# A change to a kernel

A Trainium2 kernel in raw Bass. Each change is traced through the code before it is run; then its result is given, and at the end why.

## The inputs

From the reference program:

~~~python
kernel_name = 'mk_seq_postln_d1_jaxref_r4_4be0c8'
_drawn_inputs = setup_inputs
def setup_inputs(seed: int=0):
    np.random.seed(seed)
    _w = jnp.asarray
    def _L0_attn_setup():
        import jax, jax.numpy as jnp
        import numpy as np
        D_MODEL = 256
        NHEAD = 16
        WIN = 128
        key = jax.random.key(seed)
        k0, k1, k2 = jax.random.split(key, 3)
        B, S = (4, 1024)
        x = jax.random.normal(k0, (B, S, D_MODEL), dtype=jnp.float32)
        Wqkv = jax.random.normal(k1, (D_MODEL, 3 * D_MODEL), dtype=jnp.float32) * 0.02
        bqkv = jnp.zeros((3 * D_MODEL,), dtype=jnp.float32)
        Wout = jax.random.normal(k2, (D_MODEL, D_MODEL), dtype=jnp.float32) * 0.02
        bout = jnp.zeros((D_MODEL,), dtype=jnp.float32)
        return {'x': x, 'Wqkv': Wqkv, 'bqkv': bqkv, 'Wout': Wout, 'bout': bout}
    _L0_attn_in = _L0_attn_setup()
    def _L0_ffn_setup():
        import jax, jax.numpy as jnp
        import numpy as np
        EPS = 1e-05
        def _quantize(W):
            gamma = jnp.mean(jnp.abs(W))
            return jnp.clip(jnp.round(W / (gamma + EPS)), -1.0, 1.0)
        key = jax.random.key(seed)
        k_x, k_w1, k_b1, k_w2, k_b2 = jax.random.split(key, 5)
        n_embd = 256
        d_ff = 4 * n_embd
        B, S = (4, 1024)
        bound1 = 1.0 / np.sqrt(n_embd)
        bound2 = 1.0 / np.sqrt(d_ff)
        x = jax.random.normal(k_x, (B, S, n_embd), dtype=jnp.float32)
        W1 = jax.random.uniform(k_w1, (d_ff, n_embd), jnp.float32, -bound1, bound1)
        b1 = jax.random.uniform(k_b1, (d_ff,), jnp.float32, -bound1, bound1)
        W2 = jax.random.uniform(k_w2, (n_embd, d_ff), jnp.float32, -bound2, bound2)
        b2 = jax.random.uniform(k_b2, (n_embd,), jnp.float32, -bound2, bound2)
        return {'x': x, 'W1': W1, 'b1': b1, 'W2': W2, 'b2': b2}
    _L0_ffn_in = _L0_ffn_setup()
    _d = {'L0_attn_x': _L0_attn_in['x'], 'L0_attn_Wqkv': _L0_attn_in['Wqkv'], 'L0_attn_bqkv': _L0_attn_in['bqkv'], 'L0_attn_Wout': _L0_attn_in['Wout'], 'L0_attn_bout': _L0_attn_in['bout'], 'L0_ffn_W1': _L0_ffn_in['W1'], 'L0_ffn_b1': _L0_ffn_in['b1'], 'L0_ffn_W2': _L0_ffn_in['W2'], 'L0_ffn_b2': _L0_ffn_in['b2']}
    _x0 = _d['L0_attn_x']
    _d['L0_attn_x'] = jax.random.normal(jax.random.fold_in(jax.random.key(seed), 1), (16, 512, 256), dtype=_x0.dtype)
    del _x0
    return _d
def setup_inputs(seed=0):
    import zlib
    import numpy as np
    out = dict(_drawn_inputs(seed))
    spreads = {'L0_attn_bqkv': (0.0, 0.1), 'L0_attn_bout': (0.0, 0.1)}
    factors = {'L0_attn_Wqkv': 8.0, 'L0_ffn_b1': 21.92, 'L0_ffn_b2': 64.0}
    for name, (base, spread) in spreads.items():
        noise = np.random.default_rng([zlib.crc32(name.encode()), seed]).standard_normal(out[name].shape)
        drawn = base * np.exp(spread * noise) if base else spread * noise
        out[name] = jnp.asarray(drawn.astype(out[name].dtype))
    for name, factor in factors.items():
        out[name] = (out[name] * factor).astype(out[name].dtype)
    return out
~~~

## The kernel

This version passes the check below. Parts that the changes do not touch are left out, as marked.

~~~python
from contextlib import ExitStack
import concourse.bass as bass
from concourse import mybir
F32 = mybir.dt.float32
F32R = mybir.dt.float32r
ALU = mybir.AluOpType
ACT = mybir.ActivationFunctionType
P = 128
B, S, D = 16, 512, 256
H, DH, W = 16, 16, 128
FF = 1024
NB = S // W
KC = D // P
FC = FF // P
QUADS = H // 4
TB = S // P
# ... lines 17 to 45 stand in the diff
def banks():
    out, n = {}, 0
    for v in range(QUADS):
        for step in SIDE[v]:
            if name_of(step) in USES_BANK:
                out[(v, step)] = n % N_SHARED
# ... lines 52 to 58 stand in the diff
        total = sum(COST.get(name_of(s), (0, 0))[0] for s in SIDE[v])
        units = [((i + SCORES_AT[0]) / UNITS * total * SCORES_AT[1], "scores", i) for i in range(UNITS)]
        units += [((i + MAXIMA_AT[0]) / UNITS * total * MAXIMA_AT[1], "max", i) for i in range(UNITS)]
        units.sort()
        at, slot = 0, []
        for s in SIDE[v]:
            cost, places = COST.get(name_of(s), (0, 0))
            slot.append([(int((pos - at) / cost * places), kind, i)
                         for pos, kind, i in units if cost and at <= pos < at + cost])
            at += cost
        out.append(slot)
# ... lines 70 to 75 stand in the diff
    return 0 <= at < B, 1 <= at <= B, 0 <= at + 1 < B, 0 <= at + 2 < B
def row_of(v, step, at):
    attn, post, nxt, nxt2 = stages(at)
    name = name_of(step)
    if name in POST:
        return (-1, None) if post else None
    if name in ("qk", "vp"):
        return (1, None) if nxt else None
# ... lines 84 to 89 stand in the diff
            return (0, v + 1) if attn else None
        return (1, 0) if nxt else None
    if v == 0:
        return (-1, 3) if post else None
    return (0, v - 1) if attn else None
def max_quad(v, at):
    attn, _, nxt, _ = stages(at)
    if v < 2:
        return (0, v + 2) if attn else None
    return (1, v - 2) if nxt else None
def dve_order(v):
    out, late, maxima = [], [], 0
# ... lines 102 to 104 left out
    for step, woven in zip(SIDE[v], WOVEN[v]):
        while late and (any(name_of(s) == NEEDS.get(name_of(step)) for _, s in late)
                        or name_of(step) in USES_BANK and len(late) >= N_SHARED):
            out.append(("side", late.pop(0)[1]))
        for _, kind, i in woven:
            if kind == "max":
# ... lines 111 to 117 stand in the diff
    return out
def steps(step):
    for row in range(-2, B + 1):
        step(row, row)
def postln_layer(nc, xT, x, wqkv, bqk, bv, wout, bout, w1T, b1, w2T, b2, out):
    ctx = ExitStack()
    with ctx:
        def sb(name, shape, dt=F32):
            return ctx.enter_context(nc.sbuf_tensor(name, shape, dt))
        def sem(name):
            return ctx.enter_context(nc.semaphore(name))
        WQKV = [sb("wqkv_hi", [P, KC, 3 * D], F32R), sb("wqkv_lo", [P, KC, 3 * D], F32R)]
# ... lines 130 to 136 stand in the diff
        BOUT = sb("bout_rep", [P, D])
        B2 = sb("b2_rep", [P, D])
        IDN = sb("identity", [P, P])
# ... lines 140 to 144 left out
        SQ = sb("q_stack", [P, 8, S], F32R)
        SK = [sb("k_stack_top", [P, 8, S], F32R), sb("k_stack_bottom", [P, 8, S], F32R)]
        VN = sb("v_next", [P, TB, D])
# ... lines 148 to 155 stand in the diff
        X1 = sb("x1", [P, TB, D])
        HID = [sb("hid_hi", [P, FC, S // 2], F32R), sb("hid_lo", [P, FC, S // 2], F32R)]
        RMAX = sb("rmax", [P, 4, NB])
        NMW = sb("neg_max", [P, 72])
        NM = NMW[:, 0:8 * NB].rearrange("p (a g n) -> p a g n", a=2, g=4)
        NMT = sb("neg_maxT", [8 * NB, W], F32R)
        ST = sb("ln_stats", [P, TB, 6])
        MV1 = sb("ln1_mv", [P, TB, 2])
        MV2 = sb("ln2_mv", [P, TB, 2])
        VE = sb("var_eps", [P, TB])
        HALF = sb("minus_half", [P, TB])
        RS1 = sb("ln1_rstd", [P, TB])
        NEG1 = sb("ln1_neg_mean", [P, TB])
        NMR1 = sb("ln1_neg_mean_rstd", [P, TB])
# ... lines 170 to 174 left out
        PST = [bank("st_a"), bank("st_b")]
        PMX = [bank(f"mx{i}") for i in range(N_MAX)]
        PG = [bank(f"shared{n}") for n in range(N_SHARED)]
        FLAT = "p c n -> p (c n)"
        PRF = PR[:, 1].rearrange("p g w -> p (g w)")
# ... lines 180 to 189 stand in the diff
        s_w1 = sem("w1_in")
# ... lines 191 to 193 left out
        s_const = sem("constants")
        s_blank = sem("blank_constants")
# ... lines 196 to 202 stand in the diff
        s_wsplit_h = sem("weights_hi")
        s_wsplit_l = sem("weights_lo")
# ... lines 205 to 216 left out
        s_mxr = sem("max_read")
        s_nmh = sem("neg_max_hi")
        s_nm = sem("neg_max_done")
        s_nmtf = sem("neg_maxT_full")
        s_nmt = sem("neg_maxT_done")
        s_nmin = [sem(f"neg_max_in{v}") for v in range(4)]
        s_stf = sem("scores_full")
        s_exp = sem("exp_done")
# ... lines 225 to 234 stand in the diff
        s_xrb = sem("x_residual_biased")
        s_opf = sem("out_proj_full")
        s_y = sem("y_done")
        s_st1 = sem("ln1_stats_done")
# ... lines 239 to 251 stand in the diff
        s_z = sem("z_done")
        s_st2 = sem("ln2_stats_done")
# ... lines 254 to 260 stand in the diff
            sp.dma_start(WQRAW, wqkv.rearrange("(c p) n -> p c n", p=P)).then_inc(s_wq, 16)
            sp.dma_start(BQK[:, :], bqk).then_inc(s_small, 16)
            sp.dma_start(BV[:, :], bv).then_inc(s_small, 16)
            def more_weights():
                for k in range(2):
                    sp.dma_start(W1RAW[k], w1T[P * k:P * k + P]).then_inc(s_w1, 16)
# ... lines 267 to 273 stand in the diff
                c, ih = v // 2, v % 2
                sp.wait_ge(s_qkh, 4 * r + 2 * c + 2)
                sp.wait_ge(s_qkl, 4 * r + 2 * c + 2)
                if first and v == 0:
                    sp.wait_ge(s_ones, 32)
                if not first:
                    sp.wait_ge(s_stf, 12 * (4 * r - 4 + v) + 12)
                if not (first and v < 2):
                    sp.wait_ge(s_mxf, 12 * (4 * r + v - 2) + 12)
# ... lines 283 to 288 left out
            def step(b, at):
                attn, post, nxt, nxt2 = stages(at)
                if nxt2:
                    if at != -2:
                        sp.wait_ge(s_xl, b + 2)
                    sp.dma_start(XRAW[:, :, :], xT[b + 2:b + 3].rearrange("a (c p) t -> p (a c) t", p=P)) \
                        .then_inc(s_x, 16)
                if at == -2:
                    more_weights()
                    sp.wait_ge(s_const, CONSTANTS)
# ... lines 299 to 308 stand in the diff
                    if v > 0 and nxt:
                        stack(b + 1, v - 1, at == -1)
# ... lines 311 to 320 stand in the diff
                    if q is not None:
                        r, vq = b + q[0], q[1]
                        sp.wait_ge(s_nmt, 4 * r + vq + 1)
                        if at is None or 4 * (at + q[0]) + vq > 1:
                            sp.wait_ge(s_stf, 12 * (4 * r + vq - 1))
# ... lines 326 to 339 stand in the diff
            pe.wait_ge(s_wsplit_h, 1)
            pe.wait_ge(s_wsplit_l, 1)
            def weight_totals():
                pe.wait_ge(s_abs, 3)
                pe.matmul(PMX[0][:, 0:2], ONES, ABS[:, 0:2], start=True, stop=False)
                pe.matmul(PMX[0][:, 0:1], ONES, ABS[:, 2:3], start=False, stop=True).then_inc(s_gam, 1)
                pe.wait_ge(s_thr, 1)
            reader = [None] * N_SHARED
# ... lines 348 to 352 left out
            def scores(b, v, i, at):
# ... lines 354 to 362 left out
                for m in BLOCKS[u]:
                    _, _, q0, n = PCOL[m]
                    col = n * (m == 0)
                    mm = pe.matmul(PST[i % 2][:, col:col + n], SK[c][:, hd, W * m:W * m + W],
                                   SQ[:, hd, q0:q0 + n], start=True, stop=True)
                mm.then_inc(s_stf, 1)
            def max_scores(r, v, i, first):
                g, u = i // 3, i % 3
                c, hd = v // 2, 4 * (v % 2) + g
                rows = slice(0, 112)
                if i == 0:
# ... lines 374 to 389 stand in the diff
                name = name_of(step)
                r = b + dr
                first = at is not None and at + dr == 0
                G, n = None, BANK.get((v, step))
                if n is not None:
                    G = PG[n] if name == "pvb" else bank_free(n, b)
                if name == "pva" or name == "pvb":
# ... lines 397 to 400 left out
                    for m in ((0, 1) if name == "pva" else (2, 3)):
                        col, pitch, q0, width = PCOL[m]
                        for g in range(4):
                            lo = col + pitch * (g % 2)
                            mm = pe.matmul(G[32 * g:32 * g + 32, q0:q0 + width], VAUG[:, vq, m, g, :],
                                           PR[:, vq % 2, g // 2, lo:lo + width], start=(m == 0), stop=(m == 3),
                                           skip_group_check=True)
# ... lines 408 to 425 stand in the diff
                        pe.wait_ge(s_xh, 2 * r + 2)
                        pe.wait_ge(s_xl, r + 1)
                    cols = slice(P * j, P * j + P)
# ... lines 429 to 431 left out
                elif name == "vp":
                    i = step[1]
                    for t in (2 * i, 2 * i + 1):
                        mm = split3(G[:, D * (t % 2):D * (t % 2) + D],
                                    lambda a, kc: XT[a][:, kc, P * t:P * t + P],
# ... lines 437 to 498 stand in the diff
                                               W2Q[:, f, :], start=(f == 0 and a == 0),
                                               stop=(f == FC - 1 and a == 1))
                    mm.then_inc(s_f2f, 1)
                    reader[n] = (s_z, 2, hf + 1, dr)
            def step(b, at):
                attn = stages(at)[0]
# ... lines 505 to 519 left out
                        def passed():
                            units(places[0] + 1)
# ... lines 522 to 531 left out
        def _(act):
            act.wait_ge(s_wq, 16)
            act.activation(WQKV[0][:, :, :], WQRAW, ACT.Identity).then_inc(s_wsplit_h, 1)
            def weight_sums(i):
# ... lines 536 to 540 left out
                else:
                    act.wait_ge(s_w2, 16)
# ... lines 543 to 552 stand in the diff
                if i == 0 and not (at == 0 and v < 2):
                    act.wait_ge(s_pvf, q - 1)
                if at == 0 and v == 1 and i == 0:
                    act.wait_ge(s_wsplit_l, 3)
                    act.wait_ge(s_quant, 2)
                first, n = ((0, 384), (768, 384), (1536, 512))[u]
                lo = first + n * (g % 2)
                act.wait_ge(s_stf, 12 * q + i + 1)
                act.activation(PR[:, v % 2, g // 2, lo:lo + n], PST[i % 2][:, 0:n], ACT.Exp, scale=SCALE) \
                    .then_inc(s_exp, 1)
            def side_work(v, step, b, dr, vq, at):
                name = name_of(step)
                r = b + dr
                first = at is not None and at + dr == 0
                n = BANK.get((v, step))
                G = PG[n] if n is not None else None
# ... lines 569 to 585 left out
                elif name == "vp":
# ... lines 587 to 590 left out
                    act.activation(VN[:, 2 * i:2 * i + 2, :].rearrange("p t d -> p (t d)"), G[:, :],
                                   ACT.Identity).then_inc(s_v, 1)
                elif name == "nmt":
                    q = 4 * r + vq
# ... lines 595 to 622 stand in the diff
                    act.wait_ge(s_opf, 2 * r + 2)
                    act.activation(X1T[0][:, i, :], G[:, :], ACT.Identity).then_inc(s_x1h, 1)
# ... lines 625 to 634 stand in the diff
                    if at == -1 and v == 0:
                        weight_sums(0)
                    for k, (step, woven) in enumerate(zip(SIDE[v], WOVEN[v])):
# ... lines 638 to 648 stand in the diff
        def _(dve):
            dve.memset(VAUG[:, :, :, :, :], 1.0).then_inc(s_const, 1)
            dve.memset(NMW[:, :], 0.0).then_inc(s_const, 1)
            dve.memset(SQ[:, :, :].bitcast(F32), 1.0).then_inc(s_const, 1)
            dve.wait_ge(s_wsplit_h, 1)
# ... lines 654 to 664 stand in the diff
                    .then_inc(s_dconst, 1)
                dve.wait_ge(s_dconst, 1)
                dve.tensor_scalar(THR[:, 2:4], THR[:, 0:2], -0.5, None, ALU.mult).then_inc(s_dconst, 1)
                dve.wait_ge(s_dconst, 2)
                dve.tensor_scalar(THR[:, 0:2], THR[:, 0:2], 0.5, None, ALU.mult).then_inc(s_thr, 1)
# ... lines 670 to 701 left out
            def side_work(v, step, b, dr, vq, at):
# ... lines 703 to 706 left out
                G = PG[n] if n is not None else None
                if step == ("xs", 1) and first:
                    dve.wait_ge(s_xh, 2)
                    dve.tensor_tensor(XT[1][:, :, :], XRAW[:, :, :], XT[0][:, :, :].bitcast(F32),
                                      ALU.subtract).then_inc(s_xl, 1)
                elif name == "qk":
                    j = step[1]
                    dve.wait_ge(s_qkh, 4 * r + j + 1)
# ... lines 715 to 738 stand in the diff
                    i = step[1]
# ... lines 740 to 742 left out
                    dve.tensor_tensor(y, G[:, :].rearrange("p (t d) -> p t d", t=2), y, ALU.add) \
                        .then_inc(s_y, 1)
# ... lines 745 to 764 stand in the diff
                    dve.tensor_tensor(X1T[1][:, i, :], G[:, :], X1T[0][:, i, :].bitcast(F32), ALU.subtract) \
                        .then_inc(s_x1l, 1)
                elif name == "f1":
# ... lines 768 to 775 stand in the diff
                    dve.wait_ge(s_x1b, r + 1)
                    z = X1[:, 2 * hf:2 * hf + 2, :]
                    dve.tensor_tensor(z, G[:, :].rearrange("p (t d) -> p t d", t=2), z, ALU.add) \
                        .then_inc(s_z, 1)
                elif name == "ln2":
                    t, hf = step[1], step[1] // 2
                    dve.wait_ge(s_mv1, 4 * r + 4)
# ... lines 783 to 816 left out
        def _(pool):
# ... lines 818 to 820 left out
            pool.affine_select(out=IDN[:, :], in_=IDN[:, :], compare_op=ALU.not_equal, fill=1.0, base=0,
                               pattern=[[-1, P]], channel_multiplier=1).then_inc(s_const, 1)
            pool.affine_select(out=BAND[:, 0:W], in_=BAND[:, 0:W], compare_op=ALU.is_ge, fill=MASKED, base=0,
                               pattern=[[1, W]], channel_multiplier=-1).then_inc(s_const, 1)
            pool.affine_select(out=BAND[:, 2 * W:3 * W], in_=BAND[:, 2 * W:3 * W], compare_op=ALU.is_ge,
                               fill=MASKED, base=0, pattern=[[-1, W]], channel_multiplier=1) \
# ... lines 827 to 833 stand in the diff
            def mask(b, v, g):
# ... lines 835 to 841 left out
                for pr_after, n in ((inner[:, :, 2 * W:3 * W], 4), (outer[:, :, 3 * W:4 * W], 2)):
                    last = pool.affine_select(out=pr_after, in_=pr_after, compare_op=ALU.is_ge, fill=0.0, base=0,
                                              pattern=[[0, n], [-1, W]], channel_multiplier=1)
                last.then_inc(s_mask, 1)
            def v_in_place(r, v, first):
# ... lines 847 to 853 stand in the diff
                name = name_of(step)
                r = b + dr
                first = at is not None and at + dr == 0
                if step == ("xs", 1) and not first:
                    pool.wait_ge(s_xh, 2 * r + 2)
                    pool.tensor_tensor(XT[1][:, :, :], XRAW[:, :, :], XT[0][:, :, :].bitcast(F32),
                                       ALU.subtract).then_inc(s_xl, 1)
                elif name == "xr":
                    pool.wait_ge(s_xr, 16 * r + 16)
                    if first:
# ... lines 864 to 878 stand in the diff
                                       ALU.add).then_inc(s_x1b, 1)
                elif name == "ln2" and step[1] % 2 == 1:
                    hf = step[1] // 2
# ... lines 882 to 888 stand in the diff
                    pool.wait_ge(s_rs2, 2 * r + hf + 1)
                    for t in (2 * hf, 2 * hf + 1):
                        pool.tensor_scalar(X1[:, t, :], X1[:, t, :], MV2[:, t, 0:1], RS2[:, t:t + 1],
                                           ALU.subtract, ALU.mult).then_inc(s_o, 1)
            def step(b, at):
                attn = stages(at)[0]
# ... lines 895 to 938 left out
~~~

## The check

Each version is built for the chip and then run in the instruction-level simulator with its race detector on. The run must end, and the outputs must be finite and agree with the reference within bounds. A version can fail by a data race, a semaphore race, a deadlock, NaN or inf, wrong values, a read of memory that it has not written, or a refusal by the build. The simulator fills memory that was never written with NaN and refuses most reads of bytes that still belong to an earlier tile.

## Change 1, to the kernel above

~~~diff
--- before.py
+++ after.py
@@ -17,29 +17,28 @@
 EPS = 1e-5
 SCALE = 1.0 / 16.0
 MASKED = -1e30
-CONSTANTS = 11
+CONSTANTS = 10
 PCOL = {1: (0, 384, 0, 384), 2: (768, 384, 128, 384), 3: (1536, 512, 256, 256), 0: (1792, 512, 0, 256)}
 PW = 2560
 SIDE = [
-    [("qk", 0), "nmt", "pva", "pvb", ("vp", 0), "ut", ("vp", 1), ("ot", 0), ("ot", 1), ("qk", 1), ("op", 0),
-     ("op", 1)],
-    [("ln1", 0), ("ln1", 1), ("ln1", 2), ("qk", 2), "nmt", ("ln1", 3), "pva", "pvb", ("x1", 0), ("x1", 1),
-     ("x1", 2), ("x1", 3), "ut", ("x1t", 0), ("x1t", 1), ("qk", 3), ("f1", 0, 0)],
-    [("f1", 0, 1), ("xs", 0), "nmt", ("f1", 0, 2), ("xs", 1), ("f1", 0, 3), "pva", "pvb", ("f2", 0), "ut",
-     ("f1", 1, 0)],
-    [("f1", 1, 1), "nmt", "xr", ("ln2", 0), ("ln2", 1), ("f1", 1, 2), ("f1", 1, 3), "pva", "pvb",
-     ("f2", 1), "ut", ("ln2", 2), ("ln2", 3)],
+    [("qk", 0), "nmt", "pva", "pvb", ("vp", 0), ("ot", 0), ("qk", 1), ("vp", 1), ("od", 1), ("ot", 1), ("op", 0),
+     ("ln1", 0), ("ln1", 1), ("op", 1)],
+    [("ln1", 2), ("ln1", 3), ("qk", 2), "nmt", "pva", "pvb", ("x1", 0), ("x1", 1), ("x1", 2), ("x1", 3), ("qk", 3),
+     ("x1t", 0), ("x1t", 1), ("f1", 0, 0)],
+    [("f1", 0, 1), ("xs", 0), "nmt", ("f1", 0, 2), ("xs", 1), ("f1", 0, 3), "pva", "pvb", ("f2", 0), ("f1", 1, 0)],
+    [("od", 0), ("f1", 1, 1), "nmt", "xr", ("ln2", 0), ("ln2", 1), ("f1", 1, 2), ("f1", 1, 3), "pva", "pvb",
+     ("f2", 1), ("ln2", 2), ("ln2", 3)],
 ]
-COST = {"qk": (3072, 6), "vp": (3072, 12), "op": (3072, 12), "ut": (1024, 4), "ot": (1024, 4), "x1t": (1024, 4),
-        "nmt": (256, 1), "f1": (2560, 10), "f2": (8192, 32), "pva": (2200, 1), "pvb": (2200, 1)}
+COST = {"qk": (3072, 6), "vp": (3072, 12), "op": (3072, 12), "x1t": (1024, 4),
+        "nmt": (256, 1), "f1": (2048, 8), "f2": (8192, 32), "pva": (2200, 1), "pvb": (2200, 1)}
 UNITS = 12
 BLOCKS = ((1,), (2,), (3, 0))
 N_MAX = 3
 SCORES_AT = (0.72, 0.92)
 MAXIMA_AT = (0.36, 0.96)
-LAG = {"ln1": 1, "ln2": 1, "qk": 1, "ot": 1, "x1t": 0, "f1": 0, "op": 1, "ut": 0, "f2": 1}
+LAG = {"ln1": 0, "ln2": 1, "qk": 1, "od": 0, "ot": 1, "x1t": 0, "f1": 0, "op": 0, "f2": 1}
 N_SHARED = 6 - N_MAX
-USES_BANK = {"pva", "ut", "qk", "ot", "op", "vp", "x1t", "f1", "f2", "nmt"}
+USES_BANK = {"pva", "qk", "op", "vp", "x1t", "f1", "f2"}
 POST = {"ot", "op", "ln1", "x1", "x1t", "f1", "f2", "ln2"}
 def name_of(step):
     return step if isinstance(step, str) else step[0]
@@ -52,7 +51,7 @@
                 n += 1
         out[(v, "pvb")] = out[(v, "pva")]
     return out
-NEEDS = {"ot": "ut", "op": "ot", "f1": "x1t", "f2": "f1"}
+NEEDS = {"ot": "od", "op": "ot", "f1": "x1t", "f2": "f1"}
 def weave():
     out = []
     for v in range(QUADS):
@@ -70,6 +69,21 @@
     return out
 BANK = banks()
 WOVEN = weave()
+def units_before(v, step, kind):
+    return sum(k == kind for woven in WOVEN[v][:SIDE[v].index(step)] for _, k, _ in woven)
+NMT_AT = [units_before(v, "nmt", "max") for v in range(QUADS)]
+assert max(NMT_AT) < UNITS
+def ffn_steps_in_u():
+    out, n, last = [], 0, 0
+    for v in range(QUADS):
+        for step in SIDE[v]:
+            if name_of(step) == "f1":
+                n += 1
+                last = n if step[2] % 2 == 0 else last
+            if step == "pvb":
+                out.append(last)
+    return out
+U_FFN = ffn_steps_in_u()
 def stages(at):
     if at is None:
         return True, True, True, True
@@ -84,6 +98,10 @@
     if name == "xs":
         return (2, None) if nxt2 else None
     if name == "xr":
+        return (0, None) if attn else None
+    if name == "od":
+        if v == 0:
+            return (-1, None) if post else None
         return (0, None) if attn else None
     if name == "nmt":
         if v < 3:
@@ -111,7 +129,7 @@
                 out.append(("max", i))
                 maxima += 1
                 due(maxima)
-        after = late[-1][0] + 1 if late and name_of(late[-1][1]) == name_of(step) in ("ln1", "ln2") else 0
+        after = late[-1][0] + 1 if late and name_of(late[-1][1]) == name_of(step) == "ln2" else 0
         late.append((max(maxima + LAG.get(name_of(step), 0), after), step))
         due(maxima)
     due(UNITS + 100)
@@ -130,7 +148,7 @@
         WOUT = [sb("wout_hi", [P, KC, D], F32R), sb("wout_lo", [P, KC, D], F32R)]
         W1Q = sb("w1q", [P, KC, FF], F32R)
         W2Q = sb("w2q", [P, FC, D], F32R)
-        B1 = sb("b1_rows", [P, FF], F32R)
+        B1C = sb("b1_cols", [P, FC])
         ONES2 = sb("ones_rows", [P, P], F32R)
         BQK = sb("bqk", [P, 4])
         BV = sb("bv_cols", [P, KC])
@@ -148,8 +166,9 @@
         VAUG = sb("v_aug", [P, QUADS, TB, 4, 32])
         PR = sb("probs", [P, 2, 2, PW])
         U = sb("u", [P, S])
-        RC = sb("recip", [P, TB * 4])
-        ON = sb("o_norm", [P, TB, D])
+        OC = sb("o_cols", [P, KC, S])
+        SC = sb("sums_cols", [P, S])
+        H32 = sb("hidden", [P, S])
         OT = [sb("oT_x1T_hi", [P, KC, S], F32R), sb("oT_x1T_lo", [P, KC, S], F32R)]
         X1T = OT
         Y = sb("y", [P, TB, D])
@@ -180,10 +199,9 @@
         HALF_W = KC * FF // 2
         WQRAW = PRF[:, 0:KC * 3 * D].rearrange("p (c n) -> p c n", c=KC)
         WORAW = PRF[:, KC * 3 * D:KC * 4 * D].rearrange("p (c n) -> p c n", c=KC)
-        W1RAW = [X1[:, :, :].rearrange(FLAT), ON[:, :, :].rearrange(FLAT)]
+        W1RAW = [X1[:, :, :].rearrange(FLAT), OC[:, :, :].rearrange(FLAT)]
         W2AT = KC * 4 * D
         W2RAW = [PRF[:, W2AT + HALF_W * k:W2AT + HALF_W * (k + 1)] for k in range(2)]
-        B1R = PRF[0:1, W2AT + 2 * HALF_W:W2AT + 2 * HALF_W + FF]
         QTMP = X1T[0][:, :, :].rearrange(FLAT)
         QUANTISED = [(1, 0), (1, 1), (0, 1), (0, 0)]
         s_wq = sem("wqkv_in")
@@ -196,7 +214,6 @@
         s_dconst = sem("threshold_steps")
         s_wo = sem("wout_b1_in")
         s_b2 = sem("bout_b2_in")
-        s_b1 = sem("b1_lo_in")
         s_abs = sem("abs_sums_done")
         s_gam = sem("abs_totals_full")
         s_thr = sem("thresholds_done")
@@ -225,10 +242,9 @@
         s_mask = sem("mask_done")
         s_pvf = sem("pv_full")
         s_u = sem("u_done")
-        s_utf = sem("uT_full")
+        s_uin = sem("u_and_sums_in")
         s_rc = sem("recip_done")
-        s_on = sem("o_norm_done")
-        s_otf = sem("oT_full")
+        s_od = sem("o_divided")
         s_oth = sem("oT_hi_done")
         s_otl = sem("oT_lo_done")
         s_xr = sem("x_residual_in")
@@ -239,13 +255,16 @@
         s_mv1 = sem("ln1_mv_done")
         s_ve = sem("var_eps_done")
         s_rs1 = sem("ln1_rstd_done")
+        s_neg = sem("ln1_neg_mean_done")
         s_nmr = sem("neg_mean_rstd")
-        s_x1 = sem("x1_done")
+        s_x1a = sem("x1_done_by_act")
+        s_x1d = sem("x1_done_by_dve")
         s_x1tf = sem("x1T_full")
         s_x1h = sem("x1T_hi_done")
         s_x1l = sem("x1T_lo_done")
         s_x1b = sem("x1_biased")
         s_f1f = sem("ffn1_full")
+        s_hr = sem("hidden_relu_done")
         s_hh = sem("hidden_hi_done")
         s_hl = sem("hidden_lo_done")
         s_f2f = sem("ffn2_full")
@@ -254,7 +273,7 @@
         s_mv2 = sem("ln2_mv_done")
         s_rs2 = sem("ln2_rstd_done")
         s_o = sem("out_done")
-        s_od = sem("out_stored")
+        s_out = sem("out_stored")
         block = ctx.enter_context(nc.Block())
         @block.sync
         def _(sp):
@@ -267,7 +286,7 @@
                 w2_place = PRF[:, W2AT:W2AT + 2 * HALF_W].rearrange("p (c n) -> p c n", c=FC)
                 sp.dma_start(w2_place, w2T.rearrange("(c p) n -> p c n", p=P)).then_inc(s_w2, 16)
                 sp.dma_start(WORAW, wout.rearrange("(c p) n -> p c n", p=P)).then_inc(s_wo, 16)
-                sp.dma_start(B1R, b1[None, :]).then_inc(s_wo, 16)
+                sp.dma_start(B1C[:, :], b1.rearrange("(c p) -> p c", p=P), allow_slow_non_contiguous=True).then_inc(s_b2, 16)
                 sp.dma_start(BOUT[:, :], bout[None, :].to_broadcast([P, D])).then_inc(s_b2, 16)
                 sp.dma_start(B2[:, :], b2[None, :].to_broadcast([P, D])).then_inc(s_b2, 16)
             def stack(r, v, first):
@@ -299,10 +318,6 @@
                     for c in range(2):
                         sp.dma_start(SK[c][124 + 2 * c:126 + 2 * c, :, :].bitcast(F32), SQ[0:2, :, :].bitcast(F32)) \
                             .then_inc(s_ones, 16)
-                if at == 0:
-                    sp.wait_ge(s_wsplit_l, 3)
-                    sp.dma_start(B1[1:2, :].bitcast(F32), Y[0:1, :, :].rearrange("p t d -> p (t d)")) \
-                        .then_inc(s_b1, 16)
                 for v in range(QUADS):
                     if v == 0 and attn:
                         stack(b, 3, at == 0)
@@ -311,10 +326,9 @@
                     if v == 3 and post:
                         store(b, 0)
                     if v == 2 and attn:
-                        if at == 0:
-                            sp.wait_ge(s_b1, 16)
-                        else:
-                            sp.wait_ge(s_x1, 4 * b)
+                        if at > 0:
+                            sp.wait_ge(s_x1a, 2 * b)
+                            sp.wait_ge(s_x1d, 2 * b)
                         sp.dma_start(Y[:, :, :], x[b:b + 1].rearrange("a (t p) d -> p (a t) d", p=P)) \
                             .then_inc(s_xr, 16)
                     q = row_of(v, "nmt", at)
@@ -326,14 +340,28 @@
                         c, ih = vq // 2, vq % 2
                         rows = SQ[124 + 2 * c:126 + 2 * c, 4 * ih:4 * ih + 4, :].bitcast(F32)
                         sp.dma_start(rows.rearrange("a g (n q) -> a (g n) q", n=NB), NMT[:, :].bitcast(F32)).then_inc(s_nmin[vq], 16)
+                    q = row_of(v, "pvb", at)
+                    if q is not None:
+                        columns(b + q[0], q[1])
                 if post:
                     store(b, 1)
+            def columns(r, vq):
+                i, q = vq // 2, 4 * r + vq
+                rows = slice(64 * (vq % 2), 64 * (vq % 2) + 64)
+                sp.wait_ge(s_u, q + 1)
+                if 2 * r + i > 0:
+                    sp.wait_ge(s_od, 2 * r + i)
+                if r > 0:
+                    sp.wait_ge(s_oth, 2 * r + i - 1)
+                    sp.wait_ge(s_otl, 2 * r + i - 1)
+                sp.dma_start(OC[rows, i, :], U[0:P:2, :]).then_inc(s_uin, 16)
+                sp.dma_start(SC[rows, :], U[1:P:2, :]).then_inc(s_uin, 16)
             def store(b, hf):
                 sp.wait_ge(s_o, 4 * (b - 1) + 2 * hf + 2)
                 sp.dma_start(out[b - 1:b, 256 * hf:256 * hf + 256].rearrange("a (t p) d -> p (a t) d", p=P),
-                             X1[:, 2 * hf:2 * hf + 2, :]).then_inc(s_od, 16)
+                             X1[:, 2 * hf:2 * hf + 2, :]).then_inc(s_out, 16)
             steps(step)
-            sp.wait_ge(s_od, 32 * B)
+            sp.wait_ge(s_out, 32 * B)
         @block.tensor
         def _(pe):
             pe.wait_ge(s_const, CONSTANTS)
@@ -374,16 +402,20 @@
                     pe.wait_ge(s_stk[v], 96 * r + 96)
                 if not (first and v == 0 and i < N_MAX):
                     pe.wait_ge(s_mxr, 12 * (4 * r + v) + i - N_MAX + 1)
+                if i == NMT_AT[(v + 2) % 4] and not (first and v == 0):
+                    pe.wait_ge(s_nmt, 4 * r + v)
                 for m in BLOCKS[u]:
                     _, _, k0, n = PCOL[m]
                     col = n * (m == 0)
                     mm = pe.matmul(PMX[i % N_MAX][:, col:col + n], SQ[rows, hd, W * m:W * m + W],
                                    SK[c][rows, hd, k0:k0 + n], start=True, stop=True)
                 mm.then_inc(s_mxf, 1)
-            def split3(ps, lhs, rhs, passed):
+            def split3(ps, lhs, rhs, passed, chunk=None):
                 terms = [(a, z, kc) for kc in range(KC) for a, z in ((0, 0), (1, 0), (0, 1))]
                 for n, (a, z, kc) in enumerate(terms):
                     passed()
+                    if chunk is not None and n % 3 == 0:
+                        chunk(kc)
                     mm = pe.matmul(ps, lhs(a, kc), rhs(z, kc), start=(n == 0), stop=(n == len(terms) - 1))
                 return mm
             def side_work(v, step, b, dr, vq, at, passed):
@@ -408,18 +440,12 @@
                     if name == "pvb":
                         mm.then_inc(s_pvf, 1)
                         reader[n] = (s_u, 4, vq + 1, dr)
-                elif name == "ut":
-                    pe.wait_ge(s_u, 4 * r + vq + 1)
-                    for t in range(TB):
-                        passed()
-                        mm = pe.transpose(G[:, P * t:P * t + P], U[:, P * t:P * t + P], IDN[:, :])
-                    mm.then_inc(s_utf, 1)
-                    reader[n] = (s_on, 4, vq + 1, dr)
                 elif name == "nmt":
-                    pe.wait_ge(s_nm, 4 * r + vq + 1)
-                    pe.transpose(G[0:72, 0:W], NMW[:, :], IDN[:, :]) \
-                        .then_inc(s_nmtf, 1)
-                    reader[n] = (s_nmt, 4, vq + 1, dr)
+                    q, i = 4 * r + vq, NMT_AT[v]
+                    pe.wait_ge(s_nm, q + 1)
+                    if i >= N_MAX and max_quad(v, at) is not None:
+                        pe.wait_ge(s_mxr, 12 * (q + 1) + i - N_MAX + 1)
+                    pe.transpose(PMX[i % N_MAX][0:72, 0:W], NMW[:, :], IDN[:, :]).then_inc(s_nmtf, 1)
                 elif name == "qk":
                     j = step[1]
                     if j == 0:
@@ -437,62 +463,53 @@
                                     lambda z, kc: WQKV[z][:, kc, 2 * D:3 * D], passed)
                     mm.then_inc(s_vf, 1)
                     reader[n] = (s_v, 2, i + 1, dr)
-                elif name == "ot":
-                    i = step[1]
-                    pe.wait_ge(s_on, 4 * r + 4)
-                    for t in range(TB):
-                        passed()
-                        mm = pe.transpose(G[:, P * t:P * t + P], ON[:, t, P * i:P * i + P], IDN[:, :])
-                    mm.then_inc(s_otf, 1)
-                    reader[n] = (s_otl, 2, i + 1, dr)
                 elif name == "op":
                     i = step[1]
-                    pe.wait_ge(s_oth, 2 * r + 2)
-                    pe.wait_ge(s_otl, 2 * r + 2)
                     if first and i == 0:
                         pe.wait_ge(s_wsplit_h, 2)
                         pe.wait_ge(s_wsplit_l, 2)
+                    def oT_half(kc):
+                        pe.wait_ge(s_oth, 2 * r + kc + 1)
+                        pe.wait_ge(s_otl, 2 * r + kc + 1)
                     for t in (2 * i, 2 * i + 1):
                         mm = split3(G[:, D * (t % 2):D * (t % 2) + D],
                                     lambda a, kc: OT[a][:, kc, P * t:P * t + P],
-                                    lambda z, kc: WOUT[z][:, kc, :], passed)
+                                    lambda z, kc: WOUT[z][:, kc, :], passed,
+                                    oT_half if i == 0 and t == 0 else None)
                     mm.then_inc(s_opf, 1)
                     reader[n] = (s_y, 2, i + 1, dr)
                 elif name == "x1t":
                     i = step[1]
-                    pe.wait_ge(s_x1, 4 * r + 4)
                     for t in range(TB):
                         passed()
+                        if i == 0:
+                            pe.wait_ge((s_x1a, s_x1d)[t % 2], 2 * r + 1 + t // 2)
                         mm = pe.transpose(G[:, P * t:P * t + P], X1[:, t, P * i:P * i + P], IDN[:, :])
                     mm.then_inc(s_x1tf, 1)
                     reader[n] = (s_x1l, 2, i + 1, dr)
                 elif name == "f1":
                     hf, p = step[1], step[2]
-                    pe.wait_ge(s_x1h, 2 * r + 2)
-                    pe.wait_ge(s_x1l, 2 * r + 2)
                     if first and hf == 0 and p == 0:
                         pe.wait_ge(s_quant, 4)
-                        pe.wait_ge(s_wsplit_h, 3)
-                        pe.wait_ge(s_b1, 16)
                     for k, f in enumerate((2 * p, 2 * p + 1)):
-                        ps = G[:, 256 * k:256 * k + 256]
-                        passed()
-                        pe.matmul(ps.rearrange("p (a t) -> p a t", a=2), B1[:, P * f:P * f + P],
-                                  ONES2[:, None, :].to_broadcast([P, 2, P]), start=True, stop=False)
                         for kc in range(KC):
+                            if hf == 0 and p == 0 and k == 0:
+                                pe.wait_ge(s_x1h, 2 * r + kc + 1)
+                                pe.wait_ge(s_x1l, 2 * r + kc + 1)
                             for a in range(2):
                                 passed()
-                                mm = pe.matmul(ps, W1Q[:, kc, P * f:P * f + P],
+                                mm = pe.matmul(G[:, 256 * k:256 * k + 256], W1Q[:, kc, P * f:P * f + P],
                                                X1T[a][:, kc, 256 * hf:256 * hf + 256],
-                                               start=False, stop=(kc == KC - 1 and a == 1))
+                                               start=(kc == 0 and a == 0), stop=(kc == KC - 1 and a == 1))
                     mm.then_inc(s_f1f, 1)
-                    reader[n] = (s_hl, 8, 4 * hf + p + 1, dr)
+                    reader[n] = (s_hr, 8, 4 * hf + p + 1, dr)
                 elif name == "f2":
                     hf = step[1]
-                    pe.wait_ge(s_hh, 8 * r + 4 * hf + 4)
-                    pe.wait_ge(s_hl, 8 * r + 4 * hf + 4)
                     for t in range(2):
                         for f in range(FC):
+                            if t == 0 and f % 2 == 0:
+                                pe.wait_ge(s_hh, 8 * r + 4 * hf + f // 2 + 1)
+                                pe.wait_ge(s_hl, 8 * r + 4 * hf + f // 2 + 1)
                             for a in range(2):
                                 passed()
                                 mm = pe.matmul(G[:, D * t:D * t + D], HID[a][:, f, P * t:P * t + P],
@@ -543,10 +560,9 @@
                     raw = PRF[:, W2AT:W2AT + 2 * HALF_W]
                     act.activation(W2Q[:, :, :].rearrange(FLAT), raw, ACT.Abs, accum_out=ABS[:, 1:2]).then_inc(s_abs, 1)
             def other_weights():
-                act.wait_ge(s_wo, 32)
+                act.wait_ge(s_wo, 16)
                 act.wait_ge(s_const, CONSTANTS)
                 act.activation(WOUT[0][:, :, :], WORAW, ACT.Identity).then_inc(s_wsplit_h, 1)
-                act.activation(B1[0:1, :], B1R, ACT.Identity).then_inc(s_wsplit_h, 1)
             def exp(b, v, i, at):
                 q = 4 * b + v
                 g, u = i // 3, i % 3
@@ -595,28 +611,30 @@
                     act.wait_ge(s_nmtf, q + 1)
                     if not (first and vq == 0):
                         act.wait_ge(s_nmin[(vq + 3) % 4], 16 * r + (0 if vq == 0 else 16))
-                    act.activation(NMT[:, :], G[0:8 * NB, 0:W], ACT.Identity).then_inc(s_nmt, 1)
+                    act.activation(NMT[:, :], PMX[NMT_AT[v] % N_MAX][0:8 * NB, 0:W], ACT.Identity).then_inc(s_nmt, 1)
                 elif name == "pvb":
                     q = 4 * r + vq
                     act.wait_ge(s_pvf, q + 1)
                     if not (first and vq == 0):
-                        act.wait_ge(s_utf, q)
+                        act.wait_ge(s_uin, 32 * q)
+                    if b > 0 and 8 * (b - 1) + U_FFN[v] > 0:
+                        act.wait_ge(s_hl, 8 * (b - 1) + U_FFN[v])
                     act.activation(U[:, :], G[:, :], ACT.Identity).then_inc(s_u, 1)
                 elif name == "ot":
                     i = step[1]
-                    act.wait_ge(s_otf, 2 * r + i + 1)
+                    act.wait_ge(s_od, 2 * r + i + 1)
                     if first:
                         act.wait_ge(s_quant, 4)
                     else:
                         act.wait_ge(s_f1f, 8 * r)
-                    act.activation(OT[0][:, i, :], G[:, :], ACT.Identity, bias=BV[:, i:i + 1]).then_inc(s_oth, 1)
+                    act.activation(OT[0][:, i, :], OC[:, i, :], ACT.Identity, bias=BV[:, i:i + 1]).then_inc(s_oth, 1)
                 elif name == "x1" and step[1] % 2 == 0:
                     t = step[1]
-                    act.wait_ge(s_nmr, 2 * r + 2)
+                    act.wait_ge(s_nmr, 2 * r + t // 2 + 1)
                     if not first:
-                        act.wait_ge(s_od, 32 * r)
+                        act.wait_ge(s_out, 32 * r)
                     act.activation(X1[:, t, :], Y[:, t, :], ACT.Identity, bias=NMR1[:, t:t + 1],
-                                   scale=RS1[:, t:t + 1]).then_inc(s_x1, 1)
+                                   scale=RS1[:, t:t + 1]).then_inc(s_x1a, 1)
                 elif name == "x1t":
                     i = step[1]
                     act.wait_ge(s_x1tf, 2 * r + i + 1)
@@ -625,10 +643,22 @@
                 elif name == "f1":
                     hf, p = step[1], step[2]
                     act.wait_ge(s_f1f, 8 * r + 4 * hf + p + 1)
+                    if first and hf == 0 and p == 0:
+                        act.wait_ge(s_b2, 48)
                     if not (first and hf == 0):
                         act.wait_ge(s_f2f, 2 * r + hf)
-                    act.activation(HID[0][:, 2 * p:2 * p + 2, :].rearrange("p f t -> p (f t)"), G[:, :],
-                                   ACT.Relu).then_inc(s_hh, 1)
+                    n, H = 8 * r + 4 * hf + p, (U, H32)[p % 2]
+                    if p % 2 == 0:
+                        act.wait_ge(s_uin, 32 * min(4 * b + v - (SIDE[v].index(step) < SIDE[v].index("pvb")), 4 * B))
+                    if n > 1:
+                        act.wait_ge(s_hl, n - 1)
+                    for k, f in enumerate((2 * p, 2 * p + 1)):
+                        last = act.activation(H[:, 256 * k:256 * k + 256], G[:, 256 * k:256 * k + 256], ACT.Relu,
+                                              bias=B1C[:, f:f + 1])
+                    last.then_inc(s_hr, 1)
+                    act.wait_ge(s_hr, n + 1)
+                    act.activation(HID[0][:, 2 * p:2 * p + 2, :].rearrange("p f t -> p (f t)"), H[:, :],
+                                   ACT.Identity).then_inc(s_hh, 1)
             def step(b, at):
                 attn = stages(at)[0]
                 for v in range(QUADS):
@@ -638,11 +668,14 @@
                         if at == -1 and v == 0 and k == 1:
                             weight_sums(1)
                             other_weights()
+                        row = row_of(v, step, at)
+                        before = name_of(step) in ("nmt", "pvb")
+                        if row is not None and before:
+                            side_work(v, step, b, *row, at)
                         for _, kind, i in woven:
                             if kind == "scores" and attn:
                                 exp(b, v, i, at)
-                        row = row_of(v, step, at)
-                        if row is not None:
+                        if row is not None and not before:
                             side_work(v, step, b, *row, at)
             steps(step)
         @block.vector
@@ -654,11 +687,9 @@
             dve.tensor_tensor(WQKV[1][:, :, :], WQRAW, WQKV[0][:, :, :].bitcast(F32), ALU.subtract) \
                 .then_inc(s_wsplit_l, 1)
             def other_weights():
-                dve.wait_ge(s_wsplit_h, 3)
+                dve.wait_ge(s_wsplit_h, 2)
                 dve.tensor_tensor(WOUT[1][:, :, :], WORAW, WOUT[0][:, :, :].bitcast(F32), ALU.subtract) \
                     .then_inc(s_wsplit_l, 1)
-                dve.tensor_tensor(Y[0:1, :, :].rearrange("p t d -> p (t d)"), B1R, B1[0:1, :].bitcast(F32),
-                                  ALU.subtract).then_inc(s_wsplit_l, 1)
             def thresholds():
                 dve.wait_ge(s_gam, 1)
                 dve.tensor_scalar(THR[:, 0:2], PMX[0][:, 0:2], 1.0 / (D * FF), EPS, ALU.mult, ALU.add) \
@@ -715,24 +746,17 @@
                     dve.scalar_tensor_tensor(QK[j][1][:, :], G[:, :], BQK[:, j:j + 1],
                                              QK[j][0][:, :].bitcast(F32), ALU.add, ALU.subtract) \
                         .then_inc(s_qkl, 1)
-                elif name == "ut":
-                    q = 4 * r + vq
-                    dve.wait_ge(s_utf, q + 1)
-                    if not (first and vq == 0):
-                        dve.wait_ge(s_on, q)
-                    sums = G[:, :].rearrange("p (a e) -> p a e", e=32)
-                    dve.reciprocal(RC[:, :], sums[:, :, 16]).then_inc(s_rc, 1)
-                    dve.wait_ge(s_rc, q + 1)
-                    if vq == 0 and not first:
-                        dve.wait_ge(s_otf, 2 * r)
-                    dve.tensor_tensor(ON[:, :, 64 * vq:64 * vq + 64].rearrange("p t (g d) -> p t g d", g=4),
-                                      sums[:, :, 0:16].rearrange("p (t g) d -> p t g d", t=TB),
-                                      RC[:, :].rearrange("p (t g) -> p t g", t=TB)[:, :, :, None]
-                                      .to_broadcast([P, TB, 4, DH]), ALU.mult).then_inc(s_on, 1)
+                elif name == "od":
+                    i = step[1]
+                    dve.wait_ge(s_uin, 128 * r + 64 * i + 64)
+                    dve.reciprocal(SC[:, :], SC[:, :]).then_inc(s_rc, 1)
+                    if i == 1:
+                        dve.wait_ge(s_rc, 2 * r + 2)
+                        dve.tensor_tensor(OC[:, i, :], OC[:, i, :], SC[:, :], ALU.mult).then_inc(s_od, 1)
                 elif name == "ot":
                     i = step[1]
                     dve.wait_ge(s_oth, 2 * r + i + 1)
-                    dve.scalar_tensor_tensor(OT[1][:, i, :], G[:, :], BV[:, i:i + 1], OT[0][:, i, :].bitcast(F32),
+                    dve.scalar_tensor_tensor(OT[1][:, i, :], OC[:, i, :], BV[:, i:i + 1], OT[0][:, i, :].bitcast(F32),
                                              ALU.add, ALU.subtract) \
                         .then_inc(s_otl, 1)
                 elif name == "op":
@@ -745,20 +769,21 @@
                 elif name == "ln1":
                     if not first:
                         dve.wait_ge(s_mv2, 4 * r)
-                        dve.wait_ge(s_x1, 4 * r)
+                        dve.wait_ge(s_x1a, 2 * r)
+                        dve.wait_ge(s_x1d, 2 * r)
                     t = step[1]
                     dve.wait_ge(s_y, 2 * r + 1 + t // 2)
                     dve.bn_stats(ST[:, t, :], Y[:, t, :]).then_inc(s_st1, 1)
-                    for t in {0: (), 3: (2, 3)}.get(t, (t - 1,)):
+                    for t in ((t - 1, t) if t % 2 else ()):
                         dve.wait_ge(s_st1, 4 * r + 1 + t)
                         dve.bn_aggr(MV1[:, t, :], ST[:, t, :]).then_inc(s_mv1, 1)
                 elif name == "x1" and step[1] % 2 == 1:
                     t = step[1]
-                    dve.wait_ge(s_rs1, r + 1)
+                    dve.wait_ge(s_rs1, 2 * r + t // 2 + 1)
                     if not first:
-                        dve.wait_ge(s_od, 32 * r)
+                        dve.wait_ge(s_out, 32 * r)
                     dve.tensor_scalar(X1[:, t, :], Y[:, t, :], MV1[:, t, 0:1], RS1[:, t:t + 1],
-                                      ALU.subtract, ALU.mult).then_inc(s_x1, 1)
+                                      ALU.subtract, ALU.mult).then_inc(s_x1d, 1)
                 elif name == "x1t":
                     i = step[1]
                     dve.wait_ge(s_x1h, 2 * r + i + 1)
@@ -768,8 +793,8 @@
                     hf, p = step[1], step[2]
                     dve.wait_ge(s_hh, 8 * r + 4 * hf + p + 1)
                     pair = [h[:, 2 * p:2 * p + 2, :].rearrange("p f t -> p (f t)") for h in HID]
-                    dve.scalar_tensor_tensor(pair[1], G[:, :], 0.0, pair[0].bitcast(F32), ALU.max,
-                                             ALU.subtract).then_inc(s_hl, 1)
+                    dve.tensor_tensor(pair[1], (U, H32)[p % 2][:, :], pair[0].bitcast(F32), ALU.subtract) \
+                        .then_inc(s_hl, 1)
                 elif name == "f2":
                     hf = step[1]
                     dve.wait_ge(s_f2f, 2 * r + hf + 1)
@@ -827,7 +852,6 @@
                 .then_inc(s_const, 1)
             pool.memset(HALF[:, :], -0.5).then_inc(s_const, 1)
             pool.memset(ONES2[:, :].bitcast(F32), 1.0).then_inc(s_const, 1)
-            pool.memset(B1[:, :].bitcast(F32), 0.0).then_inc(s_const, 1)
             for half in SK:
                 pool.memset(half[:, :, :].bitcast(F32), 0.0).then_inc(s_const, 1)
             pool.wait_ge(s_const, CONSTANTS)
@@ -847,7 +871,7 @@
                 pool.wait_ge(s_v, 2 * r + 2)
                 if not first:
                     pool.wait_ge(s_pvf, 4 * (r - 1) + v + 1)
-                pool.tensor_copy(VAUG[:, v, :, :, 0:DH],
+                pool.tensor_copy(VAUG[:, v, :, :, 0:2 * DH:2],
                                  VN[:, :, 64 * v:64 * v + 64].rearrange("p t (g d) -> p t g d", g=4)) \
                     .then_inc(s_va, 1)
             def side_work(v, step, b, dr, vq, at):
@@ -864,15 +888,20 @@
                         pool.wait_ge(s_b2, 32)
                     pool.tensor_tensor(Y[:, :, :], Y[:, :, :], BOUT[:, None, :].to_broadcast([P, TB, D]),
                                        ALU.add).then_inc(s_xrb, 1)
-                elif step == ("ln1", 3):
-                    pool.wait_ge(s_mv1, 4 * r + 4)
-                    pool.tensor_scalar(VE[:, :], MV1[:, :, 1], 1.0, EPS, ALU.mult, ALU.add).then_inc(s_ve, 1)
-                    pool.wait_ge(s_ve, 3 * r + 1)
-                    pool.tensor_tensor(RS1[:, :], VE[:, :], HALF[:, :], ALU.pow).then_inc(s_rs1, 1)
-                    pool.tensor_scalar(NEG1[:, :], MV1[:, :, 0], -1.0, None, ALU.mult).then_inc(s_nmr, 1)
-                    pool.wait_ge(s_rs1, r + 1)
-                    pool.wait_ge(s_nmr, 2 * r + 1)
-                    pool.tensor_tensor(NMR1[:, :], NEG1[:, :], RS1[:, :], ALU.mult).then_inc(s_nmr, 1)
+                elif name == "ln1" and step[1] % 2 == 1:
+                    hf = step[1] // 2
+                    two = slice(2 * hf, 2 * hf + 2)
+                    pool.wait_ge(s_mv1, 4 * r + 2 * hf + 2)
+                    pool.tensor_scalar(VE[:, two], MV1[:, two, 1], 1.0, EPS, ALU.mult, ALU.add).then_inc(s_ve, 1)
+                    pool.tensor_scalar(NEG1[:, two], MV1[:, two, 0], -1.0, None, ALU.mult).then_inc(s_neg, 1)
+                    pool.wait_ge(s_ve, 4 * r + 1 + hf)
+                    pool.tensor_tensor(RS1[:, two], VE[:, two], HALF[:, two], ALU.pow).then_inc(s_rs1, 1)
+                    pool.wait_ge(s_neg, 2 * r + hf + 1)
+                    pool.wait_ge(s_rs1, 2 * r + hf + 1)
+                    pool.tensor_tensor(NMR1[:, two], NEG1[:, two], RS1[:, two], ALU.mult).then_inc(s_nmr, 1)
+                elif step == ("od", 0):
+                    pool.wait_ge(s_rc, 2 * r + 1)
+                    pool.tensor_tensor(OC[:, 0, :], OC[:, 0, :], SC[:, :], ALU.mult).then_inc(s_od, 1)
                 elif name == "x1t" and step[1] == 1:
                     pool.wait_ge(s_x1tf, 2 * r + 2)
                     pool.tensor_tensor(X1[:, :, :], X1[:, :, :], B2[:, None, :].to_broadcast([P, TB, D]),
@@ -882,7 +911,7 @@
                     two = slice(2 * hf, 2 * hf + 2)
                     pool.wait_ge(s_mv2, 4 * r + 2 * hf + 2)
                     pool.tensor_scalar(VE[:, two], MV2[:, two, 1], 1.0, EPS, ALU.mult, ALU.add).then_inc(s_ve, 1)
-                    pool.wait_ge(s_ve, 3 * r + 2 + hf)
+                    pool.wait_ge(s_ve, 4 * r + 3 + hf)
                     pool.tensor_tensor(RS2[:, two], VE[:, two], HALF[:, two], ALU.pow).then_inc(s_rs2, 1)
                     if at == B:
                         return
~~~

### Trace

1. Hunks, in order.
   - `CONSTANTS` goes from 11 to 10. `SIDE`, `COST`, `LAG`, `USES_BANK` and `NEEDS` are rearranged; "ut" goes and "od" comes.
   - `NMT_AT` and `U_FFN` are added, and `row_of` gains "od".
   - `B1` rows become `B1C` [P, 8]. `RC` and `ON` become `OC`, `SC` and `H32`. `W1RAW[1]` aliases `OC`.
   - Semaphores: `s_b1`, `s_utf`, `s_on`, `s_otf` and `s_x1` go. `s_uin`, `s_od` (now the divide), `s_neg`, `s_x1a`, `s_x1d`, `s_hr` and `s_out` come.
   - SP: the `b1` load moves from `s_wo` to `s_b2`, the low-row copy of b1 goes, and `columns` is added.
   - PE: nmt uses `PMX`, waits are split by kc, t and f, and the bias matmul goes.
   - ACT: nmt reads `PMX`; "ot" reads `OC`; f1 runs Relu with bias into `U` or `H32`, then copies.
   - DVE: "od", ln1 in pairs, f1 low from `U`/`H32`. Pool: V at even columns, ln1 halves, "od" 0, new `s_ve` counts.

2. Constants. DVE increments `s_const` 3 times. Pool's printed increments are identity 1, band 2, `HALF` 1, `ONES2` 1 and `SK` 2, after the `B1` memset goes. The sum is 3 + 7 = 10, equal to `CONSTANTS`. Closed by that count.

3. V layout. `VAUG[:, v, :, :, 0:2 * DH:2]` names columns 0, 2, ..., 30, which is 16 elements, so it matches the source. Odd columns keep the memset 1.0. PV output for head g then holds values at partitions 32g+2d and sums at 32g+2d+1. `U[0:P:2, :]` has 64 rows, ordered g then d, into 64 rows of `OC`. The partition step of 2 is in dim 0 of a DMA, not a compute operand. Closed.

4. Is `U` overwritten under a `columns` DMA? For q=0 there is no wait. For q=1 ACT has `act.wait_ge(s_uin, 32 * q)` = 32, both DMAs of q=0. Last, q=63 waits 2016. The DMAs of q need `s_u >= q + 1`, so no later pair can contribute early. DVE's `128 * r + 64 * i + 64` gives 64 at r=0, i=0 (q=0 and 1), 128 at i=1, and 2048 at r=15, i=1. All are full totals. Closed.

5. `SC` and `OC` reuse. At r=0, vq=2 SP waits `s_od` 1, met by Pool's multiply after `s_rc` 1. At r=1, vq=0 it waits `s_od` 2 and `s_oth`, `s_otl` 1, so "ot" 0 has read `OC[:, 0]`. At r=1, vq=2 the waits are 3, 2 and 2. DVE's own multiply waits `s_rc` 2r+2 after its reciprocal. Closed among these users.

6. `OC` against the W1 load. Does `columns(0, 0)` overwrite raw W1 before it is quantised? Its only wait is `s_u` 1. ACT waits `s_quant` 2 at quad 1's first exp, and `QUANTISED = [(1, 0), (1, 1), (0, 1), (0, 0)]` suggests that the OC part is third. The quantising code and the producers of PE's inputs are left out, so an ordering through them can neither be shown nor excluded. This remains open as a possible race.

7. nmt in `PMX`. During v, nmt handles q = 4b+v+1 and the maxima being issued are those of q+1. The bank i%3 was last used by unit i-3, whose read makes `s_mxr` equal 12(q+1)+i-2. The wait is `12 * (q + 1) + i - N_MAX + 1`, the same. The next user, max unit i, waits `s_nmt` 4r+v = q+1, which ACT gives after reading. If i < 3, `s_nm` follows the reads of all q's maxima. Closed.

8. f1 buffers. n=0 uses `U`, n=1 `H32`, and n=2 waits `s_hl` 1. For p=0 in v=1, "f1" follows pvb, so the wait is 32(4b+1), covering q=4b. At b=16 the `min` gives 32*64. In reverse, pvb waits `8 * (b - 1) + U_FFN[v]`. `U_FFN` works out as 0, 0, 3, 7, each the last even p issued before that pvb. At b=2, v=0 it is 8, all of the previous row. `act.wait_ge(s_hr, n + 1)` orders the copy behind the Relu. Closed.

9. ln1 counts. Per row there are two `s_ve` increments from ln1 and two from ln2: 4r+1, 4r+2, 4r+3, 4r+4. The waits `4 * r + 1 + hf` and `4 * r + 3 + hf` match. ACT and DVE each write two X1 tiles, so `2 * r + 1 + t // 2` reaches 2r+2. Closed.

10. `s_b2`. The increments are now three, all from back-to-back SP DMAs: `B1C`, `BOUT` and `B2`, 16 each, total 48. ACT's new first f1 wait is `act.wait_ge(s_b2, 48)`, the full total. Pool's wait in "xr" is an unchanged context line: `pool.wait_ge(s_b2, 32)`. Before, 32 was the total of two loads. Does 32 still mean that `BOUT` and `B2` have landed?

11. By its count alone it does not. `B1C` plus `BOUT` gives 32 with `B2` absent; `B1C` plus `B2` gives 32 with `BOUT` absent; partial counts of all three also reach 32. The Trainium skill's page "DMA: Bandwidth & Descriptors" says that completion is not FIFO per issuing engine, and that when DMAs in flight share a semaphore an intermediate value does not tell which bytes have landed. `B1C` is [128, 8] with 4-byte runs, and no wait separates its issue from the others.

12. Could another wait cover Pool? "xr" first runs at at=0, v=3, then reads `BOUT` straight away. `s_xr` counts a later DMA from the same SP queue. ACT's 48 wait is in ("f1", 0, 0) with row b-1, so at at=1, v=1, after the first "xr". Pool's read of `B2` at ("x1t", 1) waits `s_x1tf`, and ("x1t", 1) precedes ("f1", 0, 0) in `SIDE[1]`, so ACT's wait does not precede it either. No other printed wait on `s_b2` comes before these reads. Unless the wait on `s_xr` covers the three loads, the fault holds on every schedule as an ambiguous wait, even where the values happen to have landed.

13. `s_wo`: only `WORAW` now increments it, and ACT waits 16. `s_wsplit_h` reaches 2 and DVE waits 2. The removed `s_b1` waits go with their DMA. Closed.

14. Ranking. The likely fault is `pool.wait_ge(s_b2, 32)` against three DMA increments totalling 48: a wait that, by its count alone, different increments can meet. The `OC` question of step 6 is only possible, because its deciding lines are left out. No deadlock shows in the counts traced. The forecast is a semaphore race on `s_b2`.

Verdict before the run: it fails with a semaphore race (chance of passing: 7 in 100).

### Result

The version deadlocked.

~~~text
DeadlockException: Deadlock detected!
simulate(): machine quiescent with 33 timeline(s) still parked — deadlock:
  core 0 I-10880: parked on SemWait { wait: SyncWait { sync_type: semaphore, id: 114, ant_name: Some("weights_lo"), wait_mode: sem_ge_imm, wait_value: Some(3), wait_reg: None }, receive_overhead_ns: 4 }
  core 0 I-120: parked on SemWait { wait: SyncWait { sync_type: semaphore, id: 134, ant_name: Some("neg_maxT_done"), wait_mode: sem_ge_imm, wait_value: Some(3), wait_reg: None }, receive_overhead_ns: 0 }
  core 0 I-14697: parked on SemWait { wait: SyncWait { sync_type: semaphore, id: 129, ant_name: Some("max_scores_full"), wait_mode: sem_ge_imm, wait_value: Some(40), wait_reg: None }, receive_overhead_ns: 7 }
  core 0 I-1655: parked on SemWait { wait: SyncWait { sync_type: semaphore, id: 140, ant_name: Some("exp_done"), wait_mode: sem_ge_imm, wait_value: Some(13), wait_reg: None }, receive_overhead_ns: 29 }
[cut]
~~~

## Trying a fix

The first line shows a wait for `weights_lo` >= 3. That is ACT's `act.wait_ge(s_wsplit_l, 3)` before exp(0, 1, 0). The change deletes DVE's b1 low-part subtraction and its increment; WQKV and WOUT leave only 2, a line that step 13 missed. `exp_done` thus stops at 12, which fits the wait for 13; ACT never reaches nmt q=2, which fits `neg_maxT_done` 3. The `max_scores_full` 40 wait fits the same stall; the other lines are cut. Count 2 covers the last split read of WORAW, all that PR still needs. The same slip, a count not recounted, is Pool's `s_b2` 32 of 48 (steps 10 to 12). Step 6's `OC` reuse by DMA also needs an order behind the third quantised part.

~~~diff
--- before.py
+++ after.py
@@ -350,4 +350,6 @@
                 rows = slice(64 * (vq % 2), 64 * (vq % 2) + 64)
                 sp.wait_ge(s_u, q + 1)
+                if q == 0:
+                    sp.wait_ge(s_quant, 3)
                 if 2 * r + i > 0:
                     sp.wait_ge(s_od, 2 * r + i)
@@ -570,5 +572,5 @@
                     act.wait_ge(s_pvf, q - 1)
                 if at == 0 and v == 1 and i == 0:
-                    act.wait_ge(s_wsplit_l, 3)
+                    act.wait_ge(s_wsplit_l, 2)
                     act.wait_ge(s_quant, 2)
                 first, n = ((0, 384), (768, 384), (1536, 512))[u]
@@ -886,5 +888,5 @@
                     pool.wait_ge(s_xr, 16 * r + 16)
                     if first:
-                        pool.wait_ge(s_b2, 32)
+                        pool.wait_ge(s_b2, 48)
                     pool.tensor_tensor(Y[:, :, :], Y[:, :, :], BOUT[:, None, :].to_broadcast([P, TB, D]),
                                        ALU.add).then_inc(s_xrb, 1)
~~~

ACT's wait becomes reachable, and Pool waits for all three bias loads, so no subset can satisfy it. The SP wait keeps the first `columns` DMA behind the quantising of the raw W1 half in `OC`. Its risk is a new deadlock if the left-out quantising comes late; the old DVE write of `ON` likely already followed it. A fault hidden behind the early deadlock in the new `PMX`, `U` or `OC` hand-overs is the larger risk. Chance of passing: 72 in 100.

The patched version passed the check.

The run confirms the reachable `s_wsplit_l` wait, and that cures the deadlock; no chip ran it. No run tested `s_b2` 48 or `s_quant` 3 alone. The latter guesses at left-out quantising lines and may add order that is not needed. "all that PR still needs" is false: `act.wait_ge(s_quant, 2)` must still protect the raw W2 in `PRF`.

## Why change 1 failed

The deciding rule is code arithmetic: a wait above the sum of all increments never ends. Before the change the b1 subtraction in DVE's `other_weights` supplied the third increment of `s_wsplit_l`. SP's own wait for 3 went with the b1 copy, while ACT's stayed. A chip would hang too: the Trainium skill's page "Debugging Trainium Hangs" names unsatisfiable semaphore waits as a cause.

The trace in hindsight. Step 13 recounted `s_wo` and `s_wsplit_h` and closed the removed `s_b1` waits, but never recounted `s_wsplit_l`, although the deleted `tensor_tensor` ended in `.then_inc(s_wsplit_l, 1)`. ACT's wait, an unchanged line of the printed kernel, stands directly above the `s_quant` wait that step 6 cites. Step 14's "No deadlock shows" rested on this gap.

Steps 10 to 12 describe a fact of the code, three DMAs totalling 48 against a wait for 32. Ranking it as the likely result was wrong. ACT stalled in quad 1 of row 0, before the first "xr" in quad 3, so the failing run could not test it, and the patched version no longer has it. Unless the wait on `s_xr` covers the three loads, step 12's "holds on every schedule" is true of an ambiguous wait alone: stale bytes are read only if a load is late. On step 6's question about `OC`, the patched version adds a wait there.

To carry over. When a change deletes an instruction that increments a semaphore, recount that semaphore's total and compare it with every remaining wait on it on all engines, including waits in unchanged lines that the diff does not print.
